# A change to a kernel

A Trainium2 kernel in Tile for eight cores. Each change is traced through the code before it is run; then its result is given, and at the end why.

## The inputs

From the reference program:

~~~python
kernel_name = 'mk_xattn_ffn_d1_seqx_r4_092552'
~~~

The reference program's inputs, by name, type and shape, before any split over the cores:

~~~text
x: bfloat16 [4, 512, 512]
ctx_1024: bfloat16 [4, 512, 256]
L0_xattn_Wq: bfloat16 [128, 256]
L0_xattn_bq: bfloat16 [128]
L0_xattn_Wk: bfloat16 [128, 256]
L0_xattn_bk: bfloat16 [128]
L0_ffn_ln1_w: bfloat16 [512]
L0_ffn_ln2_w: bfloat16 [512]
L0_ffn_wq: bfloat16 [512, 2048]
L0_ffn_wk: bfloat16 [512, 2048]
L0_ffn_wv: bfloat16 [512, 2048]
L0_ffn_wo: bfloat16 [2048, 512]
L0_ffn_gate_w: bfloat16 [16, 512]
L0_ffn_eg_w: bfloat16 [16, 352, 512]
L0_ffn_eu_w: bfloat16 [16, 352, 512]
L0_ffn_ed_w: bfloat16 [16, 512, 352]
L0_ffn_sg_w: bfloat16 [704, 512]
L0_ffn_su_w: bfloat16 [704, 512]
L0_ffn_sd_w: bfloat16 [512, 704]
~~~

## The kernel

This version passes the check below.

~~~python
import numpy as np
from concourse import bass, mybir
from concourse.libnrt import (
    PhysicalAddress,
    get_dma_mask_from_physical,
    logical_to_physical_core_id,
)
F32 = mybir.dt.float32
F16 = mybir.dt.float16
BF16 = mybir.dt.bfloat16
I32 = mybir.dt.int32
AF = mybir.ActivationFunctionType
ALU = mybir.AluOpType
AX = mybir.AxisListType
P = 128
NH = 8
NE = 8
I = 352
I_START = (0, 128, 224)
BATCH = ("core_a", "core_b")
def input_shard_spec():
    return {
        "x": (BATCH, None, None),
        "ctx_1024": (BATCH, None, None),
        "L0_ffn_wq": (None, "hbm"),
        "L0_ffn_wk": (None, "hbm"),
        "L0_ffn_wv": (None, "hbm"),
        "L0_ffn_wo": ("hbm", None),
        "L0_ffn_eg_w": ("hbm", None, None),
        "L0_ffn_eu_w": ("hbm", None, None),
        "L0_ffn_ed_w": ("hbm", None, None),
        "L0_ffn_sg_w": ("hbm", None),
        "L0_ffn_su_w": ("hbm", None),
        "L0_ffn_sd_w": (None, "hbm"),
    }
def phys(logical, node):
    return logical_to_physical_core_id(logical, node, trn_type="TRN2")
def route(arm, rank):
    dst = phys(arm.logical - arm.logical % 8 + rank, arm.node_id_4)
    pa = PhysicalAddress.from_phys(dst)
    return dict(pid=pa.pnc, routing_id=pa.rid, dma_engine_mask=get_dma_mask_from_physical(arm.pa.phys, dst))
def kernel(tc, ins, outs):
    nc = tc.nc
    V, S, G, T, SP = nc.vector, nc.scalar, nc.gpsimd, nc.tensor, nc.sync
    W = {k.replace("L0_ffn_", "").replace("L0_xattn_", "xa_"): v for k, v in ins.items()}
    out = outs[0]
    with (
        tc.tile_pool(name="const", bufs=1) as cp,
        tc.tile_pool(name="weights", bufs=1) as wp,
        tc.tile_pool(name="acts", bufs=1) as ap,
        tc.tile_pool(name="work", bufs=2) as kp,
        tc.psum_pool(name="mm", bufs=6) as mm,
        tc.psum_pool(name="acc", bufs=1) as accp,
    ):
        def bank(shape, dt=F32):
            return mm.tile(shape, dt, name="bank", tag="bank")
        xaw = cp.tile([P, 2, 256], BF16, name="xaw", tag="ln2")
        S.dma_start(out=xaw[:, 0], in_=W["xa_Wq"][:, :])
        S.dma_start(out=xaw[:, 1], in_=W["xa_Wk"][:, :])
        ctxT = ap.tile([P, 2, 512], BF16, name="ctxT")
        SP.dma_start_transpose(out=ctxT[:], in_=W["ctx_1024"][0])
        x_sb = ap.tile([P, 4, 512], BF16, name="x_sb")
        for c in range(2):
            S.dma_start(out=x_sb[:, 2 * c:2 * c + 2],
                        in_=W["x"][0, c * 256:(c + 1) * 256].rearrange("(t p) d -> p t d", p=P))
        xab = cp.tile([P, 2], BF16, name="xab")
        with nc.allow_non_contiguous_dma(reason="bias columns"):
            G.dma_start(out=xab[:, 0:1], in_=W["xa_bq"][:].rearrange("(p o) -> p o", o=1))
            G.dma_start(out=xab[:, 1:2], in_=W["xa_bk"][:].rearrange("(p o) -> p o", o=1))
        ln1 = cp.tile([P, 512], BF16, name="ln1")
        SP.dma_start(out=ln1[:], in_=W["ln1_w"][:].partition_broadcast(P))
        wqkv = []
        for j, nm in enumerate(("wq", "wk", "wv")):
            t = wp.tile([P, 4, 1024], BF16, name=nm)
            SP.dma_start(out=t[:], in_=W[nm].rearrange("(k p) n -> p k n", p=P))
            wqkv.append(t)
        wo = wp.tile([P, 8, 512], BF16, name="wo")
        SP.dma_start(out=wo[:], in_=W["wo"].rearrange("(k p) n -> p k n", p=P))
        ln2 = cp.tile([P, 512], BF16, name="ln2", tag="ln2")
        SP.dma_start(out=ln2[:], in_=W["ln2_w"][:].partition_broadcast(P))
        gateT = wp.tile([P, 4, 16], BF16, name="gateT")
        SP.dma_start_transpose(out=gateT[:], in_=W["gate_w"][:, :])
        gT, uT, dT = [], [], []
        for j in range(5):
            n = 1 if j == 0 else 2
            g = wp.tile([P, 4, n * I], BF16, name=f"gT{j}")
            u = wp.tile([P, 4, n * I], BF16, name=f"uT{j}")
            d = wp.tile([P, 3, n * 512], BF16, name=f"dT{j}")
            if j == 0:
                src = (W["sg_w"][:, :], W["su_w"][:, :], W["sd_w"][:, :])
            else:
                es = slice(2 * j - 2, 2 * j)
                src = tuple(W[k][es].rearrange("e a b -> (e a) b") for k in ("eg_w", "eu_w", "ed_w"))
            SP.dma_start_transpose(out=g[:], in_=src[0])
            SP.dma_start_transpose(out=u[:], in_=src[1])
            SP.dma_start_transpose(out=d[:, 0:2], in_=src[2][:, 0:256])
            SP.dma_start_transpose(out=d[:, 2:3], in_=src[2][:, 224:352])
            G.memset(d[0:32, 2, :], 0.0)
            gT.append(g), uT.append(u), dT.append(d)
        def expert(e):
            if e is None:
                return gT[0], uT[0], dT[0], 0, 0
            j, o = e // 2 + 1, e % 2
            return gT[j], uT[j], dT[j], o * I, o * 512
        id16 = cp.tile([P, P], F16, name="id16")
        idb = cp.tile([P, P], BF16, name="idb")
        mask = cp.tile([P, P], BF16, name="mask")
        for t in (idb, id16):
            G.memset(t[:], 0.0)
            G.affine_select(out=t[:], in_=t[:], compare_op=ALU.not_equal, fill=1.0, base=0,
                            pattern=[[-1, P]], channel_multiplier=1)
        mhalf = cp.tile([P, 4], F32, name="mhalf")
        G.memset(mhalf[:], -0.5)
        G.memset(mask[:], 0.0)
        G.affine_select(out=mask[:], in_=mask[:], compare_op=ALU.is_ge, fill=-1e9, base=0,
                        pattern=[[-1, P]], channel_multiplier=1)
        ones = cp.tile([P, P], F16, name="ones")
        tri = cp.tile([P, P], F16, name="tri")
        G.memset(ones[:], 1.0)
        G.affine_select(out=tri[:], in_=ones[:], compare_op=ALU.is_ge, fill=0.0, base=0,
                        pattern=[[1, P]], channel_multiplier=-1)
        iota_i = cp.tile([P, P], I32, name="iota_i")
        iota = cp.tile([P, P], F16, name="iota")
        G.iota(iota_i[:], pattern=[[1, P]], base=1, channel_multiplier=0)
        G.tensor_copy(iota[:], iota_i[:])
        xabf = cp.tile([P, 2], F32, name="xabf")
        V.tensor_copy(xabf[:], xab[:])
        def pow_mhalf(dst, src, mul, add, n):
            t = kp.tile([P, 4], F32, name="rs_t")
            G.tensor_scalar(out=t[:, :n], in0=src, scalar1=mul, scalar2=add, op0=ALU.mult, op1=ALU.add)
            G.tensor_tensor(out=dst, in0=t[:, :n], in1=mhalf[:, :n], op=ALU.pow)
            return t
        xawT = kp.tile([P, 2, 2, P], BF16, name="xawT", tag="prob0", bufs=3)
        ps = bank([P, 2, 2, P], BF16)
        for j in range(2):
            for c in range(2):
                T.transpose(ps[:, j, c], xaw[:, j, c * P:(c + 1) * P], idb[:])
        V.tensor_copy(xawT[:], ps[:])
        stat = ap.tile([P, 4, 2], F32, name="stat")
        rstd = ap.tile([P, 4], F32, name="rstd")
        def x_stats(ts):
            for t in ts:
                bs = kp.tile([P, 6], F32, name="bs")
                V.bn_stats(out=bs[:], in_=x_sb[:, t])
                V.bn_aggr(out=stat[:, t], in_=bs[:])
        qk = ap.tile([P, 2, 512], F16, name="qk")
        for j in range(2):
            ps = bank([P, 512])
            for c in range(2):
                T.matmul(ps[:], lhsT=xawT[:, j, c], rhs=ctxT[:, c], start=c == 0, stop=c == 1)
            if j:
                V.tensor_scalar(out=qk[:, j], in0=ps[:], scalar1=xabf[:, j:j + 1], scalar2=None, op0=ALU.add)
            else:
                S.activation(out=qk[:, j], in_=ps[:], func=AF.Identity, bias=xabf[:, j:j + 1], scale=1.0)
        x_stats(range(4))
        pow_mhalf(rstd[:], stat[:, :, 1], 1.0, 1e-5, 4)
        att = ap.tile([P, 4, 512], F16, name="att")
        xn = ap.tile([P, 4, 512], F16, name="xn")
        for m in range(4):
            ps = bank([P, 512])
            T.matmul(ps[:], lhsT=qk[:, 0, m * P:(m + 1) * P], rhs=qk[:, 1], start=True, stop=True)
            st = kp.tile([P, 3], F32, name="xa_st", bufs=4)
            V.tensor_reduce(out=st[:, 0:1], in_=ps[:], axis=AX.X, op=ALU.max, negate=True)
            S.activation(out=att[:, m], in_=ps[:], func=AF.Exp, bias=st[:, 0:1], scale=1.0, accum_out=st[:, 1:2])
            V.reciprocal(st[:, 2:3], st[:, 1:2])
            V.tensor_scalar(out=att[:, m], in0=att[:, m], scalar1=st[:, 2:3], scalar2=None, op0=ALU.mult)
        for t in range(4):
            G.tensor_scalar(out=xn[:, t], in0=x_sb[:, t], scalar1=stat[:, t, 0:1],
                            scalar2=rstd[:, t:t + 1], op0=ALU.subtract, op1=ALU.mult) if t % 2 else \
                V.tensor_scalar(out=xn[:, t], in0=x_sb[:, t], scalar1=stat[:, t, 0:1],
                                scalar2=rstd[:, t:t + 1], op0=ALU.subtract, op1=ALU.mult)
        xnT = ap.tile([P, 4, 512], F16, name="xnT")
        attT = ap.tile([P, 4, 512], F16, name="attT")
        for dst, src, ev in ((xnT, xn, (S.copy, S.copy)), (attT, att, (V.tensor_copy, S.copy))):
            for half in range(2):
                ps = bank([P, 2, 512], F16)
                for kk in range(2):
                    k = 2 * half + kk
                    for t in range(4):
                        T.transpose(ps[:, kk, t * P:(t + 1) * P], src[:, t, k * P:(k + 1) * P], id16[:])
                ev[half](dst[:, 2 * half:2 * half + 2], ps[:])
        x1 = ap.tile([P, 4, 512], F16, name="x1")
        y = ap.tile([P, 4, 512], F16, name="y")
        hT = ap.tile([P, 4, 512], F16, name="hT", tag="att")
        stat2 = ap.tile([P, 4, 2], F32, name="stat2")
        f1 = ap.tile([P, 4], F32, name="f1")
        x1ps = []
        for t in range(4):
            ps = bank([P, 512]) if t < 2 else accp.tile([P, 512], F32, name=f"acc{t % 2}")
            T.matmul(ps[:], lhsT=idb[:], rhs=x_sb[:, t], start=True, stop=False)
            for k in range(4):
                T.matmul(ps[:], lhsT=xnT[:, k, t * P:(t + 1) * P], rhs=attT[:, k], start=False, stop=k == 3)
            x1ps.append(ps)
        def norm1(c):
            cs = slice(2 * c, 2 * c + 2)
            for t in range(2 * c, 2 * c + 2):
                bs = kp.tile([P, 6], F32, name="bs")
                V.bn_stats(out=bs[:], in_=x1ps[t][:])
                V.bn_aggr(out=stat2[:, t], in_=bs[:])
            var = stat2[:, cs, 1]
            t2 = pow_mhalf(f1[:, cs], var, 1.0 + 1e-6, 1e-11, 2)
            h = kp.tile([P, 2, 512], F16, name="h", bufs=1)
            hps = bank([P, 4, 256], F16)
            for i, t in enumerate(range(2 * c, 2 * c + 2)):
                V.tensor_scalar(out=y[:, t], in0=x1ps[t][:], scalar1=stat2[:, t, 0:1],
                                scalar2=f1[:, t:t + 1], op0=ALU.subtract, op1=ALU.mult)
                S.copy(x1[:, t], x1ps[t][:])
                V.tensor_tensor(out=h[:, i], in0=y[:, t], in1=ln1[:], op=ALU.mult)
                for k in range(4):
                    T.transpose(hps[:, k, i * P:(i + 1) * P], h[:, i, k * P:(k + 1) * P], id16[:])
            S.copy(hT[:, :, c * 256:(c + 1) * 256], hps[:])
            rs = kp.tile([P, 2], F32, name="rs")
            pow_mhalf(rs[:], var, 1.0, 1e-5, 2)
            G.tensor_tensor(out=rs[:], in0=rs[:], in1=t2[:, :2], op=ALU.mult)
            G.tensor_tensor(out=rs[:], in0=rs[:], in1=f1[:, cs], op=ALU.mult)
            for i, t in enumerate(range(2 * c, 2 * c + 2)):
                G.tensor_scalar(out=y[:, t], in0=y[:, t], scalar1=rs[:, i:i + 1], scalar2=None, op0=ALU.mult)
        norm1(0)
        kT = ap.tile([P, NH, 512], F16, name="kT")
        v = ap.tile([P, 4, 1024], F16, name="v")
        sendb = ap.tile([P, 4, 512], F16, name="sendb", tag="xnT")
        iscale = float(1.0 / np.sqrt(np.float32(128)))
        qTs, probs, aos, aoTs = {}, {}, {}, {}
        def v_proj(t, n):
            ps = bank([P, 512])
            for k in range(4):
                T.matmul(ps[:], lhsT=hT[:, k, t * P:(t + 1) * P],
                         rhs=wqkv[2][:, k, n * 512:(n + 1) * 512], start=k == 0, stop=k == 3)
            (S.copy if n else V.tensor_copy)(v[:, t, n * 512:(n + 1) * 512], ps[:])
        def st_proj(c, hd):
            tok = slice(c * 256, (c + 1) * 256)
            ps = bank([P, 2, 256])
            for j in range(2):
                for k in range(4):
                    T.matmul(ps[:, j], lhsT=wqkv[j][:, k, hd * P:(hd + 1) * P], rhs=hT[:, k, tok],
                             start=k == 0, stop=k == 3)
            qT = kp.tile([P, 256], F16, name="qT", bufs=3)
            S.mul(qT[:], ps[:, 0], iscale)
            S.copy(kT[:, hd, tok], ps[:, 1])
            qTs[c, hd] = qT
        def st_score(c, hd):
            qT = qTs.pop((c, hd))
            for i in range(2):
                q0, n = (2 * c + i) * P, (2 * c + i + 1) * P
                ps = bank([P, 512])
                T.matmul(ps[:, :n], lhsT=qT[:, i * P:(i + 1) * P], rhs=kT[:, hd, :n], start=True, stop=False)
                T.matmul(ps[:, q0:n], lhsT=idb[:], rhs=mask[:], start=False, stop=True)
                p = kp.tile([P, 512], F16, name="prob", tag=f"prob{i}", bufs=3)
                st = kp.tile([P, 3], F32, name="at_st", bufs=6)
                V.tensor_reduce(out=st[:, 0:1], in_=ps[:, :n], axis=AX.X, op=ALU.max, negate=True)
                S.activation(out=p[:, :n], in_=ps[:, :n], func=AF.Exp, bias=st[:, 0:1], scale=1.0, accum_out=st[:, 1:2])
                V.reciprocal(st[:, 2:3], st[:, 1:2])
                V.tensor_scalar(out=p[:, :n], in0=p[:, :n], scalar1=st[:, 2:3], scalar2=None, op0=ALU.mult)
                probs[c, hd, i] = p
        def st_trans(c, hd):
            nk = 2 * c + 2
            ps = bank([P, 4, 256], F16)
            for i in range(2):
                for j in range(2 * c + i + 1):
                    T.transpose(ps[:, j, i * P:(i + 1) * P], probs[c, hd, i][:, j * P:(j + 1) * P], id16[:])
            pT = kp.tile([P, 4, 256], F16, name="pT", bufs=2)
            V.tensor_copy(pT[:, 0:nk - 1], ps[:, 0:nk - 1])
            S.copy(pT[:, nk - 1, P:], ps[:, nk - 1, P:])
            probs[c, hd] = pT
        def st_av(c, hd):
            nk = 2 * c + 2
            pT = probs.pop((c, hd))
            if hd == 0:
                aoTs[c] = ap.tile([P, NH, 256], F16, name="aoT")
            if hd % 2 == 0:
                aos[c] = bank([P, 2, 256])
            ao = aos[c]
            for j in range(nk):
                q0 = P if j == nk - 1 else 0
                T.matmul(ao[:, hd % 2, q0:], lhsT=v[:, j, hd * P:(hd + 1) * P], rhs=pT[:, j, q0:],
                         start=j == 0, stop=j == nk - 1)
            if hd % 2:
                V.tensor_copy(aoTs[c][:, hd - 1:hd + 1], ao[:])
        def out_proj(c):
            for i in range(2):
                ps = accp.tile([P, 512], F32, name=f"acc{i}")
                for hd in range(NH):
                    T.matmul(ps[:], lhsT=aoTs[c][:, hd, i * P:(i + 1) * P], rhs=wo[:, hd], start=hd == 0, stop=hd == NH - 1)
                (S.copy if i else V.tensor_copy)(sendb[:, 2 * c + i], ps[:])
        items = [(c, hd) for c in range(2) for hd in range(NH)]
        extra = {1: lambda: [v_proj(t, n) for n in range(2) for t in range(2)], 2: lambda: norm1(1)}
        for n in range(4):
            extra[5 + n] = lambda n=n: v_proj(2 + n // 2, n % 2)
        extra[12] = lambda: out_proj(0)
        for s in range(len(items) + 4):
            for lag, stage in ((0, st_proj), (1, st_score), (3, st_trans), (4, st_av)):
                if 0 <= s - lag < len(items):
                    stage(*items[s - lag])
            if s in extra:
                extra[s]()
        out_proj(1)
        half = V.snap(V.partition_id() % 2)
        recvb = ap.tile([P, 4, 512], F16, name="recvb", tag="xn")
        G.memset(recvb[:], 0.0)
        h2T = ap.tile([P, 2, 4, 256], F16, name="h2T", tag="x_sb")
        fin = ap.tile([P, 4, 512], BF16, name="fin", tag="att")
        prec = ap.tile([P, 2, 512], BF16, name="prec", tag="ctxT")
        own = ap.tile([P, 2, 512], BF16, name="own", tag="qk")
        gath = [wp.tile([P, 8, 512], BF16, name=f"gath{c}", tag=t) for c, t in enumerate(("wk", "wv"))]
        G.memset(prec[:], 0.0)
        for c in range(2):
            G.memset(gath[c][:], 0.0)
        moe = wp.tile([P, 4096], BF16, name="moe", tag="wo")
        selWT = [kp.tile([P, NE, 256], F16, name="selWT0", bufs=1),
                 ap.tile([P, NE, 256], F16, name="selWT1", tag="attT")]
        xg = [kp.tile([P, 4, 2, 512], F16, name="xg0", bufs=1),
              wp.tile([P, 4, 2, 512], F16, name="xg1", tag="wq")]
        with tc.collective(replica_groups=[list(range(8))], sems=2, shared_outs=[recvb[:]]) as cc:
            for c in range(2):
                cs = slice(2 * c, 2 * c + 2)
                for arm in tc.SwitchCoreId([mybir.EngineType.Pool], n=512):
                    cc.remote_dma(recvb[:, cs], sendb[:, cs], remote_sem=cc.sems[c], **route(arm, (arm.logical % 8) ^ 1))
                cc.wait_inc(cc.sems[c], 16, acquire=[recvb[:, cs]], expected_ns=4000)
        h2s, cwls, posms = {}, {}, {}
        def norm2(c):
            ms = kp.tile([P, 2], F32, name="ms")
            x2s = []
            h2 = kp.tile([P, 2, 512], F16, name="h2", bufs=2)
            for i, t in enumerate(range(2 * c, 2 * c + 2)):
                x2 = kp.tile([P, 512], F32, name=f"x2_{i}", bufs=1)
                x2s.append(x2)
                G.tensor_tensor(out=x2[:], in0=sendb[:, t], in1=recvb[:, t], op=ALU.add)
                G.tensor_tensor(out=x2[:], in0=x2[:], in1=y[:, t], op=ALU.add)
                S.activation(out=h2[:, i], in_=x2[:], func=AF.Square, accum_out=ms[:, i:i + 1])
            r = kp.tile([P, 2], F32, name="r_x2")
            pow_mhalf(r[:], ms[:], 1.0 / 512, 1e-6, 2)
            ps = bank([P, 4, 256], F16)
            for i in range(2):
                V.scalar_tensor_tensor(out=h2[:, i], in0=x2s[i][:], scalar=r[:, i:i + 1], in1=ln2[:],
                                       op0=ALU.mult, op1=ALU.mult)
                for k in range(4):
                    T.transpose(ps[:, k, i * P:(i + 1) * P], h2[:, i, k * P:(k + 1) * P], id16[:])
            V.tensor_copy(h2T[:, c], ps[:])
            for i, t in enumerate(range(2 * c, 2 * c + 2)):
                G.tensor_tensor(out=x1[:, t], in0=x1[:, t], in1=x2s[i][:], op=ALU.add)
            h2s[c] = h2
        def router(c):
            msk = kp.tile([P, 2, NE], F16, name="msk")
            for i in range(2):
                lg = bank([P, 16])
                for k in range(4):
                    T.matmul(lg[:], lhsT=h2T[:, c, k, i * P:(i + 1) * P], rhs=gateT[:, k], start=k == 0, stop=k == 3)
                top = kp.tile([P, 8], F32, name="top")
                V.max(out=top[:], in_=lg[:])
                nm = kp.tile([P, 1], F32, name="nm")
                V.tensor_scalar(out=nm[:], in0=top[:, 0:1], scalar1=-1.0, scalar2=None, op0=ALU.mult)
                ex = kp.tile([P, 16], F32, name="ex")
                S.activation(out=ex[:], in_=lg[:], func=AF.Exp, bias=nm[:], scale=1.0)
                cw = kp.tile([P, 16], F32, name="cw")
                sm = kp.tile([P, 2], F32, name="sm")
                V.scalar_tensor_tensor(out=cw[:], in0=lg[:], scalar=top[:, 5:6], in1=ex[:],
                                       op0=ALU.is_ge, op1=ALU.mult, accum_out=sm[:, 0:1])
                V.reciprocal(sm[:, 1:2], sm[:, 0:1])
                cwl = kp.tile([P, NE], F32, name="cwl", bufs=4)
                V.tensor_scalar(out=cwl[:], in0=cw[:, bass.ds(half * NE, NE)], scalar1=sm[:, 1:2], scalar2=None, op0=ALU.mult)
                V.tensor_scalar(out=msk[:, i], in0=cwl[:], scalar1=0.0, scalar2=None, op0=ALU.is_gt)
                pp = bank([P, NE])
                for a in range(i + 1):
                    T.matmul(pp[:], lhsT=(tri if a == i else ones)[:], rhs=msk[:, a], start=a == 0, stop=a == i)
                posm = kp.tile([P, NE], F32, name="posm", bufs=4)
                V.tensor_tensor(out=posm[:], in0=pp[:], in1=msk[:, i], op=ALU.mult)
                cwls[c, i], posms[c, i] = cwl, posm
        def dispatch(c):
            sel = kp.tile([P, 2, NE, P], F16, name="sel", bufs=1)
            selW = kp.tile([P, 2, NE, P], F16, name="selW", bufs=1)
            for gr in range(2):
                for i in range(2):
                    for e in range(4 * gr, 4 * gr + 4):
                        V.tensor_scalar(out=sel[:, i, e], in0=iota[:], scalar1=posms[c, i][:, e:e + 1], scalar2=None,
                                        op0=ALU.is_equal)
                        G.tensor_scalar(out=selW[:, i, e], in0=iota[:], scalar1=posms[c, i][:, e:e + 1],
                                        scalar2=cwls[c, i][:, e:e + 1], op0=ALU.is_equal, op1=ALU.mult)
                for k in range(4):
                    ps = bank([P, 512])
                    for i in range(2):
                        T.matmul(ps[:], lhsT=h2s[c][:, i, k * P:(k + 1) * P],
                                 rhs=sel[:, i, 4 * gr:4 * gr + 4].rearrange("p e s -> p (e s)"),
                                 start=i == 0, stop=i == 1)
                    (S.copy if k % 2 else V.tensor_copy)(xg[c][:, k, gr], ps[:])
                ps = bank([P, 4, 256], F16)
                for e in range(4):
                    for i in range(2):
                        T.transpose(ps[:, e, i * P:(i + 1) * P], selW[:, i, 4 * gr + e], id16[:])
                V.tensor_copy(selWT[c][:, 4 * gr:4 * gr + 4], ps[:])
        accs = {}
        def shared(c):
            g, u, d, _, _ = expert(None)
            accs[c] = [accp.tile([P, 512], F32, name=f"acc{i}") for i in range(2)]
            b0, b1, b2 = (bank([P, 2, 256]) for _ in range(3))
            for wt, dst in ((g, (b0[:, 0], b0[:, 1], b1[:, 0])), (u, (b2[:, 0], b2[:, 1], b1[:, 1]))):
                for it, i0 in enumerate(I_START):
                    for k in range(4):
                        T.matmul(dst[it], lhsT=wt[:, k, i0:i0 + P], rhs=h2T[:, c, k], start=k == 0, stop=k == 3)
            sg = moe[:, 0:768].rearrange("p (t n) -> p t n", t=3)
            hh = moe[:, 768:1536].rearrange("p (t n) -> p t n", t=3)
            S.activation(out=sg[:, 0:2], in_=b0[:], func=AF.Silu)
            S.activation(out=sg[:, 2], in_=b1[:, 0], func=AF.Silu)
            V.tensor_tensor(out=hh[:, 0:2], in0=b2[:], in1=sg[:, 0:2], op=ALU.mult)
            V.tensor_tensor(out=hh[:, 2], in0=b1[:, 1], in1=sg[:, 2], op=ALU.mult)
            for i in range(2):
                for it in range(3):
                    T.matmul(accs[c][i][:], lhsT=hh[:, it, i * P:(i + 1) * P], rhs=d[:, it], start=it == 0, stop=False)
        hhs, ys = {}, {}
        def ex_up(c, e):
            g, u, d, io, do = expert(e)
            gp, up = bank([P, 3, P]), bank([P, 3, P])
            for wt, dst in ((g, gp), (u, up)):
                for it, i0 in enumerate(I_START):
                    for k in range(4):
                        T.matmul(dst[:, it], lhsT=wt[:, k, io + i0:io + i0 + P],
                                 rhs=xg[c][:, k, e // 4, (e % 4) * P:(e % 4 + 1) * P], start=k == 0, stop=k == 3)
            o = 1536 + 768 * (e % 2)
            sg = moe[:, o:o + 384].rearrange("p (t n) -> p t n", t=3)
            hh = moe[:, o + 384:o + 768].rearrange("p (t n) -> p t n", t=3)
            S.activation(out=sg, in_=gp[:], func=AF.Silu)
            V.tensor_tensor(out=hh, in0=up[:], in1=sg, op=ALU.mult)
            hhs[c, e] = hh
        def ex_down(c, e):
            _, _, d, _, do = expert(e)
            ps = bank([P, 512])
            for it in range(3):
                T.matmul(ps[:], lhsT=hhs[c, e][:, it], rhs=d[:, it, do:do + 512], start=it == 0, stop=it == 2)
            o = 3072 + 512 * (e % 2)
            ys[c, e] = moe[:, o:o + 512]
            (S.copy if e % 2 else V.tensor_copy)(ys[c, e], ps[:])
        def ex_combine(c, e):
            for i in range(2):
                T.matmul(accs[c][i][:], lhsT=selWT[c][:, e, i * P:(i + 1) * P], rhs=ys[c, e],
                         start=False, stop=e == NE - 1)
        def experts(c, hooks):
            for s in range(NE + 2):
                for lag, stage in ((0, ex_up), (1, ex_down), (2, ex_combine)):
                    if 0 <= s - lag < NE:
                        stage(c, s - lag)
                if s in hooks:
                    hooks[s]()
        with tc.collective(replica_groups=[list(range(8))], sems=4, stream="out",
                           shared_outs=[prec[:], gath[0][:], gath[1][:]]) as cc:
            def finish(c):
                for i, t in enumerate(range(2 * c, 2 * c + 2)):
                    V.scalar_tensor_tensor(out=fin[:, t], in0=x1[:, t], scalar=0.5, in1=accs[c][i][:],
                                           op0=ALU.mult, op1=ALU.add)
                for arm in tc.SwitchCoreId([mybir.EngineType.Pool], n=512):
                    r = arm.logical % 8
                    t = 2 * c + 1 - r % 2
                    cc.remote_dma(prec[:, c:c + 1], fin[:, t:t + 1], remote_sem=cc.sems[c], **route(arm, r ^ 1))
                cc.wait_inc(cc.sems[c], 16, acquire=[prec[:, c:c + 1]], expected_ns=3000)
                V.tensor_tensor(out=own[:, c], in0=fin[:, bass.ds(2 * c + half, 1)], in1=prec[:, c:c + 1], op=ALU.add)
                for arm in tc.SwitchCoreId([mybir.EngineType.Pool], n=512):
                    r = arm.logical % 8
                    cc.remote_dma(gath[c][:, r:r + 1], own[:, c:c + 1], remote_sem=cc.sems[2 + c], **route(arm, 0))
                    if r == 0:
                        total = sum(
                            bin(get_dma_mask_from_physical(phys(arm.logical + q, arm.node_id_4), arm.pa.phys)).count("1")
                            for q in range(8)
                        )
                        cc.wait_inc(cc.sems[2 + c], total, acquire=[gath[c][:]])
                for hf in range(2):
                    SP.dma_start(
                        out=out.rearrange("b (c h p) d -> c h p b d", c=2, h=2)[c, hf],
                        in_=gath[c].rearrange("p (b h) d -> p h b d", h=2)[:, hf])
            norm2(0)
            router(0)
            dispatch(0)
            shared(0)
            experts(0, {2: lambda: norm2(1), 3: lambda: router(1), 4: lambda: dispatch(1)})
            finish(0)
            shared(1)
            experts(1, {})
            finish(1)
~~~

## The check

Each version is built for the chip and then run in the instruction-level simulator with its race detector on. The run must end, and the outputs must be finite and agree with the reference within bounds. A version can fail by a data race, a semaphore race, a deadlock, NaN or inf, wrong values, a read of memory that it has not written, or a refusal by the build. The simulator fills memory that was never written with NaN and refuses most reads of bytes that still belong to an earlier tile. Tile gives a tile its slot at its first write; tiles of one tag take their slots in the order in which the code first writes them, while other ready work may be reordered; a deadlock over slots is found when the kernel is built. The race detector takes semaphore waits and drains, with what follows from them, as order. Queue order serves between TensorE's matmuls and transposes, except in the row-tile case below; on another engine it does not order a compute instruction's write after an earlier compute instruction's read, whatever the distance. It also counts as data races, when nothing orders them, two engines on one PSUM bank and 32-partition quadrant, reads included; two matmuls from different row tiles of one tiling mode into one bank and quadrant; and two Pool instructions in which different Q7 cores both read or both write the same 16 partitions, the cores being counted from each operand's start partition. A wait on an engine's compute instruction covers its earlier compute instructions. Most reads of SBUF or PSUM bytes last written under another tensor's name are refused, padding included.

## Change 1, to the kernel above

~~~diff
--- before.py
+++ after.py
@@ -119,7 +119,7 @@
         G.memset(ones[:], 1.0)
         G.affine_select(out=tri[:], in_=ones[:], compare_op=ALU.is_ge, fill=0.0, base=0,
                         pattern=[[1, P]], channel_multiplier=-1)
-        iota_i = cp.tile([P, P], I32, name="iota_i")
+        iota_i = kp.tile([P, P], I32, name="iota_i", tag="qT", bufs=3)
         iota = cp.tile([P, P], F16, name="iota")
         G.iota(iota_i[:], pattern=[[1, P]], base=1, channel_multiplier=0)
         G.tensor_copy(iota[:], iota_i[:])
@@ -199,7 +199,7 @@
                 V.bn_aggr(out=stat2[:, t], in_=bs[:])
             var = stat2[:, cs, 1]
             t2 = pow_mhalf(f1[:, cs], var, 1.0 + 1e-6, 1e-11, 2)
-            h = kp.tile([P, 2, 512], F16, name="h", bufs=1)
+            h = kp.tile([P, 2, 512], F16, name="h", tag="h2", bufs=2)
             hps = bank([P, 4, 256], F16)
             for i, t in enumerate(range(2 * c, 2 * c + 2)):
                 V.tensor_scalar(out=y[:, t], in0=x1ps[t][:], scalar1=stat2[:, t, 0:1],
@@ -278,22 +278,10 @@
                 V.tensor_copy(aoTs[c][:, hd - 1:hd + 1], ao[:])
         def out_proj(c):
             for i in range(2):
-                ps = accp.tile([P, 512], F32, name=f"acc{i}")
+                ps = bank([P, 512])
                 for hd in range(NH):
                     T.matmul(ps[:], lhsT=aoTs[c][:, hd, i * P:(i + 1) * P], rhs=wo[:, hd], start=hd == 0, stop=hd == NH - 1)
                 (S.copy if i else V.tensor_copy)(sendb[:, 2 * c + i], ps[:])
-        items = [(c, hd) for c in range(2) for hd in range(NH)]
-        extra = {1: lambda: [v_proj(t, n) for n in range(2) for t in range(2)], 2: lambda: norm1(1)}
-        for n in range(4):
-            extra[5 + n] = lambda n=n: v_proj(2 + n // 2, n % 2)
-        extra[12] = lambda: out_proj(0)
-        for s in range(len(items) + 4):
-            for lag, stage in ((0, st_proj), (1, st_score), (3, st_trans), (4, st_av)):
-                if 0 <= s - lag < len(items):
-                    stage(*items[s - lag])
-            if s in extra:
-                extra[s]()
-        out_proj(1)
         half = V.snap(V.partition_id() % 2)
         recvb = ap.tile([P, 4, 512], F16, name="recvb", tag="xn")
         G.memset(recvb[:], 0.0)
@@ -301,21 +289,12 @@
         fin = ap.tile([P, 4, 512], BF16, name="fin", tag="att")
         prec = ap.tile([P, 2, 512], BF16, name="prec", tag="ctxT")
         own = ap.tile([P, 2, 512], BF16, name="own", tag="qk")
-        gath = [wp.tile([P, 8, 512], BF16, name=f"gath{c}", tag=t) for c, t in enumerate(("wk", "wv"))]
         G.memset(prec[:], 0.0)
-        for c in range(2):
-            G.memset(gath[c][:], 0.0)
-        moe = wp.tile([P, 4096], BF16, name="moe", tag="wo")
         selWT = [kp.tile([P, NE, 256], F16, name="selWT0", bufs=1),
                  ap.tile([P, NE, 256], F16, name="selWT1", tag="attT")]
-        xg = [kp.tile([P, 4, 2, 512], F16, name="xg0", bufs=1),
-              wp.tile([P, 4, 2, 512], F16, name="xg1", tag="wq")]
-        with tc.collective(replica_groups=[list(range(8))], sems=2, shared_outs=[recvb[:]]) as cc:
-            for c in range(2):
-                cs = slice(2 * c, 2 * c + 2)
-                for arm in tc.SwitchCoreId([mybir.EngineType.Pool], n=512):
-                    cc.remote_dma(recvb[:, cs], sendb[:, cs], remote_sem=cc.sems[c], **route(arm, (arm.logical % 8) ^ 1))
-                cc.wait_inc(cc.sems[c], 16, acquire=[recvb[:, cs]], expected_ns=4000)
+        moe = kp.tile([P, 2688], BF16, name="moe", bufs=1)
+        xg = [wp.tile([P, 4, 2, 512], F16, name="xg0", tag="wq"),
+              None]
         h2s, cwls, posms = {}, {}, {}
         def norm2(c):
             ms = kp.tile([P, 2], F32, name="ms")
@@ -373,8 +352,6 @@
                     for e in range(4 * gr, 4 * gr + 4):
                         V.tensor_scalar(out=sel[:, i, e], in0=iota[:], scalar1=posms[c, i][:, e:e + 1], scalar2=None,
                                         op0=ALU.is_equal)
-                        G.tensor_scalar(out=selW[:, i, e], in0=iota[:], scalar1=posms[c, i][:, e:e + 1],
-                                        scalar2=cwls[c, i][:, e:e + 1], op0=ALU.is_equal, op1=ALU.mult)
                 for k in range(4):
                     ps = bank([P, 512])
                     for i in range(2):
@@ -382,12 +359,26 @@
                                  rhs=sel[:, i, 4 * gr:4 * gr + 4].rearrange("p e s -> p (e s)"),
                                  start=i == 0, stop=i == 1)
                     (S.copy if k % 2 else V.tensor_copy)(xg[c][:, k, gr], ps[:])
-                ps = bank([P, 4, 256], F16)
-                for e in range(4):
-                    for i in range(2):
-                        T.transpose(ps[:, e, i * P:(i + 1) * P], selW[:, i, 4 * gr + e], id16[:])
-                V.tensor_copy(selWT[c][:, 4 * gr:4 * gr + 4], ps[:])
+            for gr in range(2):
+                for i in range(2):
+                    for e in range(4 * gr, 4 * gr + 4):
+                        V.tensor_scalar(out=selW[:, i, e], in0=iota[:], scalar1=posms[c, i][:, e:e + 1],
+                                        scalar2=cwls[c, i][:, e:e + 1], op0=ALU.is_equal, op1=ALU.mult)
+            selWs[c] = selW
+        def scatter(c, gr):
+            ps = bank([P, 4, 256], F16)
+            for e in range(4):
+                for i in range(2):
+                    T.transpose(ps[:, e, i * P:(i + 1) * P], selWs[c][:, i, 4 * gr + e], id16[:])
+            (S.copy if gr else V.tensor_copy)(selWT[c][:, 4 * gr:4 * gr + 4], ps[:])
+        selWs = {}
         accs = {}
+        def glu(dst, g, u, a, b):
+            t = kp.tile([P, 512], F32, name="tanh", bufs=2)
+            t = t[:, :a * b].rearrange("p (a b) -> p a b", a=a)
+            S.activation(out=t, in_=g, func=AF.Tanh, scale=0.5)
+            V.scalar_tensor_tensor(out=t, in0=t, scalar=1.0, in1=g, op0=ALU.add, op1=ALU.mult)
+            V.scalar_tensor_tensor(out=dst, in0=t, scalar=0.5, in1=u, op0=ALU.mult, op1=ALU.mult)
         def shared(c):
             g, u, d, _, _ = expert(None)
             accs[c] = [accp.tile([P, 512], F32, name=f"acc{i}") for i in range(2)]
@@ -396,12 +387,9 @@
                 for it, i0 in enumerate(I_START):
                     for k in range(4):
                         T.matmul(dst[it], lhsT=wt[:, k, i0:i0 + P], rhs=h2T[:, c, k], start=k == 0, stop=k == 3)
-            sg = moe[:, 0:768].rearrange("p (t n) -> p t n", t=3)
-            hh = moe[:, 768:1536].rearrange("p (t n) -> p t n", t=3)
-            S.activation(out=sg[:, 0:2], in_=b0[:], func=AF.Silu)
-            S.activation(out=sg[:, 2], in_=b1[:, 0], func=AF.Silu)
-            V.tensor_tensor(out=hh[:, 0:2], in0=b2[:], in1=sg[:, 0:2], op=ALU.mult)
-            V.tensor_tensor(out=hh[:, 2], in0=b1[:, 1], in1=sg[:, 2], op=ALU.mult)
+            hh = moe[:, 0:768].rearrange("p (t n) -> p t n", t=3)
+            glu(hh[:, 0:2], b0[:], b2[:], 2, 256)
+            glu(hh[:, 2:3], b1[:, 0:1], b1[:, 1:2], 1, 256)
             for i in range(2):
                 for it in range(3):
                     T.matmul(accs[c][i][:], lhsT=hh[:, it, i * P:(i + 1) * P], rhs=d[:, it], start=it == 0, stop=False)
@@ -414,18 +402,16 @@
                     for k in range(4):
                         T.matmul(dst[:, it], lhsT=wt[:, k, io + i0:io + i0 + P],
                                  rhs=xg[c][:, k, e // 4, (e % 4) * P:(e % 4 + 1) * P], start=k == 0, stop=k == 3)
-            o = 1536 + 768 * (e % 2)
-            sg = moe[:, o:o + 384].rearrange("p (t n) -> p t n", t=3)
-            hh = moe[:, o + 384:o + 768].rearrange("p (t n) -> p t n", t=3)
-            S.activation(out=sg, in_=gp[:], func=AF.Silu)
-            V.tensor_tensor(out=hh, in0=up[:], in1=sg, op=ALU.mult)
+            o = 1536 + 384 * (e % 3)
+            hh = moe[:, o:o + 384].rearrange("p (t n) -> p t n", t=3)
+            glu(hh, gp[:], up[:], 3, P)
             hhs[c, e] = hh
         def ex_down(c, e):
             _, _, d, _, do = expert(e)
             ps = bank([P, 512])
             for it in range(3):
                 T.matmul(ps[:], lhsT=hhs[c, e][:, it], rhs=d[:, it, do:do + 512], start=it == 0, stop=it == 2)
-            o = 3072 + 512 * (e % 2)
+            o = 512 * (e % 3)
             ys[c, e] = moe[:, o:o + 512]
             (S.copy if e % 2 else V.tensor_copy)(ys[c, e], ps[:])
         def ex_combine(c, e):
@@ -433,12 +419,47 @@
                 T.matmul(accs[c][i][:], lhsT=selWT[c][:, e, i * P:(i + 1) * P], rhs=ys[c, e],
                          start=False, stop=e == NE - 1)
         def experts(c, hooks):
-            for s in range(NE + 2):
-                for lag, stage in ((0, ex_up), (1, ex_down), (2, ex_combine)):
+            for s in range(NE + 3):
+                for lag, stage in ((0, ex_up), (1, ex_down), (3, ex_combine)):
                     if 0 <= s - lag < NE:
                         stage(c, s - lag)
                 if s in hooks:
                     hooks[s]()
+        items = [(c, hd) for c in range(2) for hd in range(NH)]
+        extra = {1: lambda: [v_proj(t, n) for n in range(2) for t in range(2)], 2: lambda: norm1(1)}
+        for n in range(4):
+            extra[5 + n] = lambda n=n: v_proj(2 + n // 2, n % 2)
+        def attention(steps):
+            for s in steps:
+                for lag, stage in ((0, st_proj), (1, st_score), (3, st_trans), (4, st_av)):
+                    if 0 <= s - lag < len(items):
+                        stage(*items[s - lag])
+                if s in extra:
+                    extra[s]()
+        attention(range(0, 12))
+        out_proj(0)
+        with tc.collective(replica_groups=[list(range(8))], sems=2, shared_outs=[recvb[:]]) as cc:
+            def exchange(c):
+                cs = slice(2 * c, 2 * c + 2)
+                for arm in tc.SwitchCoreId([mybir.EngineType.Pool], n=512):
+                    cc.remote_dma(recvb[:, cs], sendb[:, cs], remote_sem=cc.sems[c], **route(arm, (arm.logical % 8) ^ 1))
+                cc.wait_inc(cc.sems[c], 16, acquire=[recvb[:, cs]], expected_ns=4000)
+            exchange(0)
+            attention(range(12, 16))
+            norm2(0)
+            router(0)
+            dispatch(0)
+            attention(range(16, 20))
+            out_proj(1)
+            exchange(1)
+        xg[1] = wp.tile([P, 4, 2, 512], F16, name="xg1", tag="wo")
+        gath = [wp.tile([P, 8, 512], BF16, name=f"gath{c}", tag=t) for c, t in enumerate(("wk", "wv"))]
+        shared(0)
+        for gr in range(2):
+            scatter(0, gr)
+        experts(0, {2: lambda: norm2(1), 3: lambda: router(1), 4: lambda: dispatch(1)})
+        for c in range(2):
+            G.memset(gath[c][:], 0.0)
         with tc.collective(replica_groups=[list(range(8))], sems=4, stream="out",
                            shared_outs=[prec[:], gath[0][:], gath[1][:]]) as cc:
             def finish(c):
@@ -464,12 +485,9 @@
                     SP.dma_start(
                         out=out.rearrange("b (c h p) d -> c h p b d", c=2, h=2)[c, hf],
                         in_=gath[c].rearrange("p (b h) d -> p h b d", h=2)[:, hf])
-            norm2(0)
-            router(0)
-            dispatch(0)
-            shared(0)
-            experts(0, {2: lambda: norm2(1), 3: lambda: router(1), 4: lambda: dispatch(1)})
             finish(0)
             shared(1)
+            for gr in range(2):
+                scatter(1, gr)
             experts(1, {})
             finish(1)
~~~

### Trace

1. Hunks in order.
 - `iota_i` moves from `cp` to `kp` tag "qT", bufs=3.
 - `h` takes tag "h2", bufs=2.
 - `out_proj` takes its PSUM from `bank` instead of `acc{i}`.
 - The attention loop and the first collective move below the MoE functions. `moe` becomes a `kp` tile of 2688 columns, `xg0` goes to tag "wq", `xg1` to "wo", and `gath` is created later.
 - In `dispatch`, `selW` moves from GpSimd to VectorE. Its transposes become `scatter(c, gr)`.
 - `Silu` becomes `glu` (Tanh plus two VectorE instructions).
 - Offsets in `moe` change to `512 * (e % 3)` and `1536 + 384 * (e % 3)`. The combine lag becomes 3 and the loop `NE + 3`.
 - `attention(steps)` and `exchange(c)` are new, and half 0's exchange, norm, router and dispatch come before the end of attention.

2. Does `iota_i` fit tag "qT"? `[P, P]` I32 is 512 bytes and `qT` `[P, 256]` F16 is 512 bytes. Both give bufs=3. `G.iota` writes it, `G.tensor_copy(iota[:], iota_i[:])` is its last reader, and later `qT` tiles take the slots in order. Only `iota`, in `cp`, is read later.

3. Tag "h2" sees first writes in the order h(0), h(1), h2(0), h2(1), each 2048 bytes, in two slots. h2(0) needs h(0) free, and its last reader is the transpose in `norm1(0)`. h2(1) needs h(1) free, read at step 2 of attention. `h2s[0]` is read by `dispatch(0)` and sits in the other slot when `norm2(1)` writes. No cycle there.

4. Attention steps. 20 steps are split 0–11, 12–15 and 16–19.
 - At s=11 `st_av` runs item 7 = (0,7), and hd odd copies the last pair into `aoTs[0]`. `out_proj(0)` then reads a complete tile.
 - At s=12 item 8 = (1,0) opens a new `ao` bank. At s=13 item 9 copies into the second `aoT` (one slot), whose predecessor was last read by `out_proj(0)` already in the code.
 - At s=15 item 11 = (1,3) closes its pair, so no `ao` bank is held while `norm2(0)`, `router(0)` and `dispatch(0)` take banks.
 - Item 15 is projected at s=15, scored at 16, transposed at 18 and applied at 19. Then `out_proj(1)` runs.

 The `extra` steps 1, 2, 5–8 lie in the first range, and removed step 12 is now the explicit call.

5. `xg0` in tag "wq": can it overwrite weights still in use? `wqkv[0]` is read by `st_proj`, last at s=15. The first write of `xg0` is in `dispatch(0)`, after `attention(range(12, 16))`. The `tile()` call stands before those reads, but the slot is given at the first write. The kernel already has this form: `ln2` is created over `xaw` before `xaw` is transposed. Size 4·2·512·2 = 8192 bytes matches `wq`.

6. `xg1` in "wo": `wo` is last read by `out_proj(1)`, and `xg1` is written in hook 4 of `experts(0)`. `xg[1]` is assigned before that hook, so the `None` is never indexed. `gath` in "wk" and "wv": last reads are s=15 and s=8, and the memsets come after `experts(0)`. Both memsets still precede the second collective that names them in `shared_outs`.

7. PSUM. `mm` has 6 banks and `accp` 2, 8 in all. `shared` holds three banks until `glu`, `ex_up` two, `ex_down` one, and each is released by a later copy or `glu` that needs no further bank. The acc tiles run x1ps[2..3], accs[0], accs[1]. `norm1(1)` frees the first, and `finish(0)` reads accs[0] before `shared(1)` writes. Accumulation from `start=it == 0` in `shared` to `stop=e == NE - 1` has one group per acc bank, so no other `first_mm` clears its bits.

8. `b1` holds two groups in one bank. Its gate group ends (k=3) before the up group starts, so the clearing of bits over the whole bank, which the Trainium skill's PSUM page describes, changes no data already summed. ScalarE's and VectorE's reads of it are tracked by Tile and serialised by bank.

9. `glu`: t = tanh(g/2), then (t+1)·g, then ·0.5·u. Since silu(g) = g·0.5·(1 + tanh(g/2)), the value is right. Each VectorE instruction has `t` in SBUF and one PSUM input (`g`, then `u`); the same skill page allows at most one. Shapes are [P,2,256], [P,1,256] and [P,3,128], and `t[:, :a * b]` has 512, 256 and 384 columns. Only written columns of `t` are read.

10. `moe` offsets. Expert `hh` occupies 1536 to 1536+1152 = 2688, exactly the tile's end. At step s, `ex_down` writes ys s−1 and `ex_combine` reads s−3. At s=3 that is slot 2 written and slot 0 read. At s=4 slot 0 is written, after combine(0) in the code. At s=10 combine(7) is the last and stops the group. `hh` for up(s) and down(s−1) differ modulo 3. Shared `hh` 0:768 overlaps ys slots 0 and 1, and its readers in `shared` precede them. These are accesses of one tile with static ranges, so Tile puts the waits; VectorE's write does not rely on queue order.

11. `selW`: VectorE reads F16 `iota` with two F32 `[P,1]` scalars, one dtype, as required. `posms` and `cwls` have bufs=4 for four (c,i). `selW` has one slot. `scatter(0, 0..1)` reads it before hook 4 writes the next. `scatter(1, ·)` follows in the last section, before `experts(1)`. `selWT[0]` is written by both `scatter` calls before any `ex_combine`. `selWs` is bound before the first call of `dispatch`.

12. Exchange. Can the cores block each other? For its data, `exchange(0)` needs only `out_proj(0)` and the peer's same data, and `exchange(1)` only what follows. Each half has its own semaphore, waits for 16, and acquires its own half of `recvb`. `norm2(0)` reads `recvb[:, 0:2]`, while the peer may write `recvb[:, 2:4]`, which is disjoint. `sendb[:, 2:4]` is written by `out_proj(1)`, disjoint from what the first DMA reads. The `recvb` memset precedes the collective. `exchange` is called before `cc` is rebound.

13. Space per partition: −512 (`iota_i`) −2048 (`h`) −8192 (`xg0` from `kp`) +5376 (`moe`) +4096 (`tanh`, two slots) = −1280 bytes. The total shrinks.

14. No fault was found. The riskiest new access is `xg0` over `wq` in mid-attention. It closes at `attention(range(12, 16))`, which contains the last `st_proj`, before `dispatch(0)`. Next comes the reuse in `moe`, closed by `e % 3` against lag 3. How a collective treats ordinary work in its body is not printed, though the second one held such work already. The forecast is a pass.

Verdict before the run: it passes the check (chance of passing: 86 in 100).

### Result

The version passed the check.

## Why change 1 passed

A near version read memory that it had not written, or went out of bounds:

~~~text
concourse.bass_interp.WorkerFailure: Worker process crashed during simulation: 3 (exit code 1)
Worker 3 raised RuntimeError: Attempt to read data for sbuf tensor gath0_2376 (id: 209) accessed memory that's potentially conflicting with
- wk_127 (line 74, id: 12)
~~~

From that version to this one:

~~~diff
--- before.py
+++ after.py
@@ -455,6 +455,10 @@
         xg[1] = wp.tile([P, 4, 2, 512], F16, name="xg1", tag="wo")
         gath = [wp.tile([P, 8, 512], BF16, name=f"gath{c}", tag=t) for c, t in enumerate(("wk", "wv"))]
+        shared(0)
+        for gr in range(2):
+            scatter(0, gr)
+        experts(0, {2: lambda: norm2(1), 3: lambda: router(1), 4: lambda: dispatch(1)})
         for c in range(2):
-            G.memset(gath[c][:, :, 0:1], 0.0)
+            G.memset(gath[c][:], 0.0)
         with tc.collective(replica_groups=[list(range(8))], sems=4, stream="out",
                            shared_outs=[prec[:], gath[0][:], gath[1][:]]) as cc:
@@ -482,8 +486,4 @@
                         out=out.rearrange("b (c h p) d -> c h p b d", c=2, h=2)[c, hf],
                         in_=gath[c].rearrange("p (b h) d -> p h b d", h=2)[:, hf])
-            shared(0)
-            for gr in range(2):
-                scatter(0, gr)
-            experts(0, {2: lambda: norm2(1), 3: lambda: router(1), 4: lambda: dispatch(1)})
             finish(0)
             shared(1)
~~~

The change could most easily have broken where `gath0` and `gath1` take over the slots of `wk` and `wv`. Every core executes `SP.dma_start(` with `in_=gath[c].rearrange("p (b h) d -> p h b d", h=2)[:, hf]`, which over both `hf` reads all of `gath[c]`. The rows, however, are sent only with `**route(arm, 0)`, so only rank 0 of the group has its eight rows filled, by its seven peers and by its own send. On the other seven cores nothing but the memset writes the tile.

`G.memset(gath[c][:], 0.0)` writes every byte under the new name, so the store on those cores reads zeros that belong to `gath`.

The near version wrote `gath[c][:, :, 0:1]`, one column of 512 in each of eight rows. The other 511 columns still held weights. Its run stopped on worker 3, on a read of `gath0_2376` conflicting with `wk_127`, the old tile of tag "wk". The message does not name the instruction, but in the code shown only the output DMA reads `gath`.

The deciding rule comes from the check and the message: most reads of SBUF or PSUM bytes last written under another tensor's name are refused, the output DMA's read of `gath` among them.

The moved `shared(0)`, `scatter` and `experts(0, ...)` lines do not write `gath`. The kernel before the change had the same full memset, placed earlier.

On a chip. No chip run of this version is shown, and a pass in the simulator leaves that open.

The trace in hindsight. The forecast was right, but no single step decided it on the line that the near version shows to matter. Step 6 is the closest: it notes that both memsets come after the last reads of `wk` and `wv` and precede the second collective. It does not say that they must cover the whole tile because cores other than rank 0 receive no rows. Step 14 ranks `xg0` over `wq` as the riskiest access and passes over `gath`.

The counts (2688 columns, 8192 bytes, the net of −1280 bytes), the stage steps and the slot orders recount correctly.

The pass settles the doubt of step 14 about ordinary work in a collective's body in the simulator.

To carry over. When a tile takes over another tile's slot and peers fill it on one core only, check that every core that reads it has first written all the bytes read, under the new name.
